# A change to a kernel

A Trainium2 kernel in raw Bass. Each change is traced through the code before it is run; then its result is given, and at the end why.

## The inputs

The reference program's inputs, by name, type and shape:

~~~text
L0_attn_query: float32 [1, 1024, 256]
L0_attn_kv_k: float32 [32, 128, 256]
L0_attn_kv_v: float32 [32, 128, 256]
L0_attn_Wq: float32 [256, 256]
L0_attn_Wo: float32 [256, 256]
L0_ffn_router_w: float32 [8, 256]
L0_ffn_w1: float32 [8, 256, 64]
L0_ffn_w2: float32 [8, 64, 256]
L0_ffn_w3: float32 [8, 256, 64]
L0_c: float32 [1, 256]
L0_wmod: float32 [256, 1536]
L1_attn_key: float32 [2, 256, 256]
L1_attn_value: float32 [2, 256, 256]
L1_attn_Wqkv: float32 [768, 256]
L1_attn_Wproj: float32 [256, 256]
L1_attn_bproj: float32 [256]
L1_ffn_ln1_w: float32 [256]
L1_ffn_ln2_w: float32 [256]
L1_ffn_wq: float32 [256, 2048]
L1_ffn_wk: float32 [256, 2048]
L1_ffn_wv: float32 [256, 2048]
L1_ffn_wo: float32 [2048, 256]
L1_ffn_gate_w: float32 [16, 256]
L1_ffn_eg_w: float32 [16, 176, 256]
L1_ffn_eu_w: float32 [16, 176, 256]
L1_ffn_ed_w: float32 [16, 256, 176]
L1_ffn_sg_w: float32 [352, 256]
L1_ffn_su_w: float32 [352, 256]
L1_ffn_sd_w: float32 [256, 352]
L1_c: float32 [1, 256]
L1_wmod: float32 [256, 1536]
~~~

## The kernel

This version passes the check below. Parts that the changes do not touch are left out, as marked.

~~~python
from contextlib import ExitStack
import numpy as np
import concourse.bass as bass
from concourse import mybir
F32 = mybir.dt.float32
BF16 = mybir.dt.bfloat16
F32R = mybir.dt.float32r
ALU = mybir.AluOpType
ACT = mybir.ActivationFunctionType
AX = mybir.AxisListType
P = 128
T = 1024
# ... lines 13 to 15 left out
H = 16
HD = 16
QH = 512
# ... lines 19 to 24 stand in the diff
        ctx.callback(self.end)
    def end(self):
        for s in self.cleared:
# ... lines 28 to 31 left out
    def sb(self, name, shape, dt=F32):
        return self.ctx.enter_context(self.nc.sbuf_tensor(f"{self.tag}_{name}", shape, dt))
    def sem(self, name):
        self.sems.append(self.nc.alloc_semaphore(name=f"{self.tag}_{name}"))
        return self.sems[-1]
    def block(self):
        return self.ctx.enter_context(self.nc.Block())
CLEARED = []
def send_rows(eng, strips, rows, sources, h, per_strip, loaded):
    at = HD * (h % 8)
    for n in strips:
        cols = slice(0, T) if per_strip is None else slice(n * per_strip, (n + 1) * per_strip)
        for m, src in enumerate(sources):
            row = STRIP * n + FIRST_ROW + HD * m
            eng.dma_start(rows[row:row + HD, :].bitcast(F32), src[at:at + HD, h // 8, cols].bitcast(F32)).then_inc(loaded, 16)
DIRECT = (H - 2, H - 1)
class Merge:
    PARTS = ((0, 8, 0), (8, DIRECT[0], 1))
# ... lines 50 to 58 stand in the diff
        self.w = sb("w", [P, DC, D])
        self.w_direct = sb("w_direct", [P, 2, D + 1])
        self.den4 = sb("den4", [P, 2, 4, P])
        self.den = sb("den", [P, 2, P])
        self.rec = sb("rec", [P, 2, P])
        self.rec_wide = sb("rec_wide", [P, T])
        self.rec_token = sb("rec_token", [P, self.STEPS])
        self.bias = sb("bias", [P, D]) if bias_dram is not None else None
        parts = range(len(self.PARTS))
        self.den_loaded, self.sums_loaded, self.den_steps, self.sum_steps = (
            [sem(f"{n}{i}") for i in parts] for n in ("den_loaded", "sums_loaded", "den_steps", "sum_steps"))
        self.rec_ready, self.rec_stored, self.wide_loaded, self.o_ready = (
            [sem(f"{n}{i}") for i in parts] for n in ("rec_ready", "rec_stored", "wide_loaded", "o_ready"))
        self.w_clear, self.w_loaded, self.w_gated, self.sel_ready = sem("w_clear"), sem("w_loaded"), sem("w_gated"), sem("sel_ready")
        self.out_full, self.out_free, self.token_ready = sem("out_full"), sem("out_free"), sem("token_ready")
        self.stats_done = sem("stats_done")
        self.bias_loaded, self.bias_scaled, self.bias_done = (
            (sem(n) for n in ("bias_loaded", "bias_scaled", "bias_done")) if bias_dram is not None else (None, None, None))
    def rows(self, n):
# ... lines 78 to 82 left out
    def place(self, lo, hi):
        n = 0 if lo < self.PARTS[0][1] else 1
        first = self.PARTS[n][0]
# ... lines 86 to 88 left out
    def load_weights(self, sp):
        for lo, hi in self.PIECES + ((DIRECT[0], H),):
            n, c, rows, den_rows = self.place(lo, hi)
# ... lines 92 to 95 left out
        h, half = u // 2, u % 2
# ... lines 97 to 107 left out
    def widen(self, sp, n):
# ... lines 109 to 111 left out
        for lo, hi in self.PIECES:
            if self.place(lo, hi)[0] == n:
                rows = self.place(lo, hi)[2]
                sp.dma_start(self.rec_wide[rows, :], self.den_dram[lo:hi, :].unsqueeze(0).broadcast_to([HD, hi - lo, T])).then_inc(self.wide_loaded[n], 16)
    def load_den(self, sp, lo, hi):
        n, c, rows, den_rows = self.place(lo, hi)
# ... lines 118 to 121 left out
    def load_sums(self, sp, lo, hi, strips):
        n, c, rows, den_rows = self.place(lo, hi)
# ... lines 124 to 127 left out
    def add_den(self, pool, n):
        rows = self.den_rows(n)
        pool.wait_ge(self.den_loaded[n], 16 * (1 + n))
        for g in (1, 2, 3):
            if g > 1:
                pool.wait_ge(self.den_steps[n], g - 1)
            first = self.den4[rows, n, 0, :] if g == 1 else self.den[rows, n, :]
            pool.tensor_tensor(self.den[rows, n, :], first, self.den4[rows, n, g, :], ALU.add).then_inc(self.den_steps[n], 1)
        pool.wait_ge(self.den_steps[n], 3)
    def add_sums(self, pool, n, strips):
        rows, c = self.rows(n), self.PARTS[n][2]
        pool.wait_ge(self.sums_loaded[n], 64 * (1 + n))
        for g in strips:
            if g > 1:
                pool.wait_ge(self.sum_steps[n], g - 1)
            first = self.o4[rows, c, 0, :] if g == 1 else self.o[rows, c, :]
            pool.tensor_tensor(self.o[rows, c, :], first, self.o4[rows, c, g, :], ALU.add).then_inc(self.sum_steps[n], 1)
        pool.wait_ge(self.sum_steps[n], strips[-1])
    def scale(self, pool, n):
        rows, c = self.rows(n), self.PARTS[n][2]
# ... lines 148 to 153 left out
    def gate_weights(self, pool):
        gate = self.gate.unsqueeze(1).broadcast_to([P, 2, D])
# ... lines 156 to 171 left out
    def reciprocals(self, dve, n):
        rows = self.den_rows(n)
# ... lines 174 to 179 left out
    def add_out(self, dve, k):
        bank = k % 4
# ... lines 182 to 195 left out
        dve.scalar_tensor_tensor(self.x[:, t, :], self.psum[:, bank, 0:D], self.rec_token[:, k:k + 1], self.x[:, t, :],
                                 ALU.mult, ALU.add).then_inc(self.out_free, 1)
# ... lines 198 to 203 left out
    def product(self, pe, k):
        bank = k % 4
        if k == 0:
            pe.wait_ge(self.s1_free, self.chunks)
# ... lines 208 to 211 left out
        if self.is_pair(k):
# ... lines 213 to 216 left out
            deep = self.rows(1)
            for a in range(2):
                token, out = slice((2 * i + a) * P, (2 * i + a + 1) * P), self.psum[:, bank, a * D:(a + 1) * D]
                pe.matmul(out, self.o[:, 0, token], self.w[:, 0, :], start=(a == 0), stop=False)
                mm = pe.matmul(out, self.o[deep, 1, token], self.w[deep, 1, :], start=False, stop=(a == 1))
# ... lines 222 to 227 stand in the diff
class Attention:
    def __init__(self, nc, ctx, psum, ident, ident_bf, tag, nkt, nb, o_dram, k_dram=None, v_dram=None, v_sb=None):
        self.nc, self.psum, self.ident, self.ident_bf, self.nkt, self.nb = nc, psum, ident, ident_bf, nkt, nb
        self.k_dram, self.v_dram, self.v_sb, self.o_dram = k_dram, v_dram, v_sb, o_dram
# ... lines 232 to 238 stand in the diff
        self.pring = 2 * self.group
        self.groups = nkt // self.group
        self.us = 2 * H
        self.chunks = self.us * self.steps
        self.early = 2
        self.long = self.groups >= 8
        self.room = room = Room(nc, ctx, tag, CLEARED)
        sb, sem = room.sb, room.sem
        if k_dram is not None:
            self.k_in = sb("k_in", [P, self.per_strip], F32)
            self.v_in = sb("v_in", [P, nkt * HD], F32)
        self.k_rows = sb("k_rows", [P, nb, self.per_strip], F32R)
        self.q_rows = sb("q_rows", [P, nb, T], F32R)
        self.v_ext = sb("v_ext", [P, nb, nkt, 32], F32)
        self.probs = sb("probs", [P, self.pring, QH], F32)
        self.o_out = sb("o_out", [P, 4, QH], F32)
        self.max_part = sb("max_part", [P, 2, 4, self.nch], F32)
        self.zeros = sb("zeros", [P, nkt * HD], F32)
# ... lines 257 to 263 stand in the diff
        self.k_set = sem("k_set")
        self.k_loaded = sem("k_loaded")
        self.k_high = sem("k_high")
        self.k_split = sem("k_split")
        self.q_loaded = [sem(f"q_loaded{b}") for b in range(nb)]
# ... lines 269 to 273 left out
        self.s1_full = sem("s1_full")
        self.s1_free = sem("s1_free")
        self.neg_ready = sem("neg_ready")
# ... lines 277 to 292 stand in the diff
    def steps_after(self, u, g):
        if self.groups >= 8:
            s = (u - 2 * DIRECT[1]) * self.groups + g - 6
# ... lines 296 to 298 left out
        s = (u - 2 * DIRECT[1]) * self.groups + g + 1
# ... lines 300 to 302 left out
    def bank_of(self, n):
        return 4 + n % self.ring
# ... lines 305 to 308 left out
    def load_first_k(self, sp):
        for piece in range(self.nch):
            for n in range(2):
                part = self.k_dram[0:HD, n * self.per_strip + piece * 512:n * self.per_strip + (piece + 1) * 512]
                sp.dma_start(self.k_in[STRIP * n + FIRST_ROW:STRIP * (n + 1), piece * 512:(piece + 1) * 512],
                             part.unsqueeze(0).broadcast_to([3, HD, 512])).then_inc(self.k_first[piece], 16)
# ... lines 315 to 337 left out
    def high_keys(self, pool, h):
        pool.wait_ge(self.k_loaded, 96 * h)
        pool.tensor_tensor(self.k_rows[:, h % self.nb, :], self.k_in[:, :], self.zeros[:, 0:1].broadcast_to([P, self.per_strip]),
                           ALU.add).then_inc(self.k_high, 1)
    def low_keys(self, pool, h):
        b = h % self.nb
        pool.wait_ge(self.k_high, h + self.nch)
        for s in range(2):
            low = slice(STRIP * s + LOW_K, STRIP * s + LOW_K + HD)
            pool.tensor_tensor(self.k_rows[low, b, :], self.k_in[low, :], self.k_rows[low, b, :],
                               ALU.subtract).then_inc(self.k_split, 1)
# ... lines 349 to 352 left out
    def copy_v(self, pool, h):
# ... lines 354 to 359 left out
        if h >= self.nb:
            pool.wait_ge(self.o_full, 2 * (h - self.nb + 1))
        z = self.zeros[:, :].rearrange("p (k d) -> p k d", d=HD)
        pool.tensor_tensor(self.v_ext[:, b, :, 0:HD], v, z, ALU.add).then_inc(self.v_ready, 1)
    def zero_maxima(self, sp, b):
        sp.wait_ge(self.zeros_ready, 1)
        zero = self.zeros[0:MROWS, 0:P].unsqueeze(1).broadcast_to([MROWS, TT, P])
        for first in (0, STRIP):
            sp.dma_start(self.q_rows[first:first + MROWS, b, :].bitcast(F32).rearrange("p (a n) -> p a n", n=P), zero).then_inc(self.q_loaded[b], 16)
    def clear_queries(self, pool):
# ... lines 370 to 376 stand in the diff
    def first_keys(self, pool):
        pool.memset(self.k_in[:, :], 1.0).then_inc(self.k_set, 1)
        pool.wait_ge(self.k_set, 1)
        pool.memset(self.zeros[:, :], 0.0).then_inc(self.zeros_ready, 1)
# ... lines 381 to 384 left out
    def make_pick(self, dve):
# ... lines 386 to 389 left out
        for first in (FIRST_ROW, LOW_K):
            dve.tensor_copy(high[:, :, first:first + HD], one.broadcast_to([HD, 2, HD])).then_inc(self.pick_ready, 1)
        dve.tensor_copy(low[:, :, LOW_K + HD:STRIP], one.broadcast_to([HD, 2, HD])).then_inc(self.pick_ready, 1)
    def prepare(self, block):
        @block.gpsimd
        def _(pool):
            pool.memset(self.zeros[:, :], 0.0).then_inc(self.zeros_ready, 1)
# ... lines 397 to 399 left out
    def run(self, block, load_q, load_kr, q_loads, merge, projection, stats, front=None, weights=None, low_weights=None):
        psum, nkt, nb, steps, groups, group, us = self.psum, self.nkt, self.nb, self.steps, self.groups, self.group, self.us
        q_rows, k_rows = self.q_rows, self.k_rows
        ahead = steps + self.shift
        raw = self.v_sb is None
# ... lines 405 to 409 left out
        def _(sp):
# ... lines 411 to 424 left out
            got = first_heads
            if raw:
                sp.wait_ge(self.v_ready, 1)
                self.load_v(sp, 1)
                for h in range(2, self.early + 1):
                    self.keys_split(sp, h - 1)
                    self.load_k(sp, h)
                    sp.wait_ge(self.v_ready, h)
# ... lines 433 to 438 stand in the diff
                    if got == 8:
                        if raw:
                            sp.wait_ge(projection.pool_low, 2)
# ... lines 442 to 448 stand in the diff
                    got += 1
                while sent < min(H, heads_split(u) + 1):
# ... lines 451 to 485 left out
        def _(pool):
            def split_max(u):
                n = u % 2
                if self.nch == 1:
                    pool.wait_ge(self.s1_free, (u + 1) * steps)
                else:
# ... lines 492 to 505 stand in the diff
            pool.wait_ge(self.turn_const, 1)
            merge.clear_weights(pool)
            if raw:
# ... lines 509 to 555 left out
        def _(pe):
            def first_wait(n):
                u, c = n // steps, n % steps
                if n >= 2:
                    pe.wait_ge(self.s1_free, n - 1)
                h = u // 2
                if raw and h == 0:
                    if c == 0:
                        pe.wait_ge(self.q_first, u + 1)
# ... lines 565 to 571 stand in the diff
                u, c = n // steps, n % steps
                b, half, (qt, ch) = (u // 2) % nb, u % 2, self.place(u, c)
                q0, k0 = half * QH + qt * P, ch * 512
                rows = self.strip_of(s)
                return pe.matmul(psum[:, 2 * (n % 2) + s, :], q_rows[rows, b, q0:q0 + P], k_rows[rows, b, k0:k0 + 512],
                                 start=True, stop=True)
            def bank_free(u, n):
                if n < self.ring:
                    u, n = u - 1, n + nkt + 1
                if u < 0:
                    return
# ... lines 583 to 605 stand in the diff
                for j in range(group * n, group * (n + 1)):
                    g, block_at = j % 4, (j % 2) * (nkt // 2) + j // 2
                    mm = pe.matmul(psum[32 * g:32 * g + 32, 7, cols], self.v_ext[:, b, block_at, :], self.probs[:, j % self.pring, cols],
# ... lines 609 to 631 stand in the diff
                    first_half(n, order[0])
                    first_half(n, order[1]).then_inc(self.s1_full, 1)
            def second(u, j):
                if j == self.turn_at and u + 1 < us:
# ... lines 636 to 681 left out
            def pick_queries(half, bank):
                cut = slice(half * QH, (half + 1) * QH)
# ... lines 684 to 736 left out
        def _(dve):
            def first_pass_chunk(n):
                u, c = n // steps, n % steps
                if self.nch == 1:
                    if c == 0 and u >= 2:
                        dve.wait_ge(self.max_ready, u - 1)
                    dve.wait_ge(self.s1_full, n + 1)
                    dve.tensor_reduce(self.neg_max[:, u % 2, c:c + 1], psum[:, 2 * (n % 2):2 * (n % 2) + 2, :], AX.XY, ALU.max,
                                      negate=True).then_inc(self.s1_free, 1)
# ... lines 746 to 748 left out
                dve.tensor_reduce(self.max_part[:, u % 2, qt, ch:ch + 1],
                                  psum[:, 2 * (n % 2):2 * (n % 2) + 2, :], AX.XY, ALU.max).then_inc(self.s1_free, 1)
                if c == steps - 1:
                    dve.wait_ge(self.s1_free, n + 1)
                    if u >= 2:
                        dve.wait_ge(self.max_ready, u - 1)
                    dve.tensor_reduce(self.neg_max[:, u % 2, :], self.max_part[:, u % 2, :, :], AX.X, ALU.max,
                                      negate=True).then_inc(self.neg_ready, 1)
            def take_sums(u):
                dve.wait_ge(self.pv_done, (u + 1) * groups)
# ... lines 759 to 770 stand in the diff
                    if n < self.chunks:
                        first_pass_chunk(n)
                    if s % 2 == 1:
# ... lines 774 to 776 left out
                if u == 4 and front is not None:
# ... lines 778 to 782 left out
            if not self.long:
                take_sums(us - 1)
# ... lines 785 to 788 left out
            dve.wait_ge(merge.stats_done, TT)
        @block.scalar
# ... lines 791 to 808 stand in the diff
            def put_first_queries(half, bank):
                act.wait_ge(self.q_set, 1)
                act.wait_ge(self.q_picked, half + 1)
                act.activation(q_rows[:, 0, half * QH:(half + 1) * QH], psum[:, bank, :],
                               ACT.Copy).then_inc(self.q_first, 1)
            if raw:
# ... lines 815 to 820 left out
            else:
# ... lines 822 to 825 left out
                load_q(act, (1,), q_rows[:, 0, :], 0, self.q_loaded[0])
                projection.high_keys(act)
                projection.chunk_done(act, 0)
                act.wait_ge(self.k_set, 1)
                load_kr(act, (1,), k_rows[:, 0, :], 0, self.q_loaded[0])
                projection.high_parts(act, 1)
# ... lines 832 to 854 stand in the diff
RMS_EPS = 1e-6
class LowWeights:
    def __init__(self, nc, ctx, router_dram, gate_dram, up_dram, down_dram):
        def sb(name, shape, dt=F32):
            return ctx.enter_context(nc.sbuf_tensor(f"low_{name}", shape, dt))
        def chunks(src):
            return src.rearrange("(c p) n -> p c n", p=P)
        self.drams = chunks(router_dram), chunks(gate_dram), chunks(up_dram), chunks(down_dram)
        self.router = sb("router", [P, DC, 8])
        self.up = sb("up", [P, 2, DC, 512], BF16)
        self.down_bf = sb("down_bf", [P, 4, D], BF16)
        self.down = sb("down", [P, 4, D], F32R)
    def semaphores(self, nc, ctx):
        room = Room(nc, ctx, "low_first", CLEARED)
        self.loaded, self.cast, self.wide = room.sem("loaded"), room.sem("cast"), room.sem("wide")
# ... lines 870 to 873 left out
    def load(self, sp, front):
        router, gate, up, down = self.drams
        sp.wait_ge(front.later_taken, 8)
        sp.dma_start(self.router[:, :, :], router).then_inc(self.loaded, 16)
        sp.dma_start(self.up_in[:, 0, :, :], gate).then_inc(self.loaded, 16)
# ... lines 879 to 892 left out
class Front:
    COL_BANK = 6
    ROWS = ((6, 0, 2, 5), (7, 0, 5, 5), (8, 0, 3, 7), (9, 0, 4, 7), (11, 1, 0, 6), (12, 1, 1, 6), (13, 1, 2, 4), (14, 1, 5, 4), (16, 1, 3, 7), (17, 1, 4, 7))
    def __init__(self, room, psum, space, ident, ident_bf, mod_col, mod_row, gates, x, h_t, wq):
        self.psum, self.ident, self.ident_bf, self.mod_col, self.mod_row, self.gates = psum, ident, ident_bf, mod_col, mod_row, gates
        self.x, self.h_t, self.wq = x, h_t, wq
        space = space[:, :, :, :].rearrange("p c g t -> p (c g t)")
        self.wmod = space[:, 0:24 * D].rearrange("p (l c n) -> p l c n", l=2, c=DC)
        self.xn = space[:, 24 * D:(24 + TT) * D].rearrange("p (t n) -> p t n", n=D)
        self.whole = space[:, 28 * D:32 * D]
        self.mod_flat = space[:, 24 * D:28 * D].rearrange("p (a n) -> p a n", n=D)
        sb, sem = room.sb, room.sem
        self.c = sb("c", [P, 2 * DC])
        self.c_exp = sb("c_exp", [P, 2 * DC])
        self.c_silu = sb("c_silu", [P, 2 * DC])
        self.c_wide = sb("c_wide", [P, 2 * DC, P])
        self.ones = sb("ones", [P, P])
        self.ones_bf = sb("ones_bf", [P, P], BF16)
        self.root = sb("root", [P, 1])
        self.stats = sb("stats", [P, TT, 6])
        self.mv = sb("mv", [P, TT, 2])
        self.var = sb("var", [P, TT])
        self.rstd = sb("rstd", [P, TT])
        self.shift = sb("shift", [P, TT])
        self.c_loaded, self.id_loaded, self.extra_loaded, self.wq_loaded = (sem(n) for n in ("c_loaded", "id_loaded", "extra_loaded", "wq_loaded"))
        self.x_loaded = [sem(f"x_loaded{i}") for i in range(2)]
        self.w_loaded = [sem(f"w_loaded{i}") for i in range(3)]
        self.exp_ready, self.silu_steps, self.ones_ready, self.wide_ready = (sem(n) for n in ("exp_ready", "silu_steps", "ones_ready", "wide_ready"))
        self.root_table, self.id_cast = sem("root_table"), sem("id_cast")
        self.cols_full, self.cols_taken, self.later_full, self.later_taken = (sem(n) for n in ("cols_full", "cols_taken", "later_full", "later_taken"))
        self.steps, self.var_ready, self.std_ready, self.rstd_ready = (sem(n) for n in ("steps", "var_ready", "std_ready", "rstd_ready"))
        self.even_ready, self.odd_ready, self.turned_x, self.h_taken = (sem(n) for n in ("even_ready", "odd_ready", "turned_x", "h_taken"))
        self.gate_steps = sem("gate_steps")
        self.h_dve, self.diagonals, self.columns = sem("h_dve"), sem("diagonals"), sem("columns")
        self.at_chunk = {row[0]: i for i, row in enumerate(self.ROWS)}
    def register(self, block, attention, c_dram, wmod_dram, ident_dram, x_dram, extra_dram, extra, wq_dram):
        first = 2 * D
# ... lines 930 to 1053 left out
        _, layer, v, bank = self.ROWS[at]
# ... lines 1055 to 1114 left out
def keep_busy(pe, psum, ident_bf, n, bank=7):
    for _ in range(n):
        pe.matmul(psum[:, bank, 0:P], ident_bf[:, :], ident_bf[:, :], start=True, stop=True)
class Normal:
    def __init__(self, r, xn=None):
        self.room = r
        self.mv = r.sb("mv", [P, TT, 2])
        self.var = r.sb("var", [P, TT])
        self.std = r.sb("std", [P, TT])
        self.rstd = r.sb("rstd", [P, TT])
        self.shift = r.sb("shift", [P, TT])
        self.xn = r.sb("xn", [P, TT, D]) if xn is None else xn
        self.steps, self.var_ready, self.std_ready, self.rstd_ready, self.shift_ready = (
            r.sem(n) for n in ("steps", "var_ready", "std_ready", "rstd_ready", "shift_ready"))
        self.even_ready, self.odd_ready, self.turned, self.h_act, self.h_dve = (
            r.sem(n) for n in ("even_ready", "odd_ready", "turned", "h_act", "h_dve"))
        self.next_loaded = r.sem("next_loaded")
# ... lines 1132 to 1134 left out
    def register(self, block, psum, x, stats, ident, ident_bf, scale_col, bias_col, h_t, loads=(), behind=20):
        mv, var, std, rstd, shift, xn = self.mv, self.var, self.std, self.rstd, self.shift, self.xn
        steps, var_ready, std_ready, rstd_ready, shift_ready = self.steps, self.var_ready, self.std_ready, self.rstd_ready, self.shift_ready
        even_ready, odd_ready, turned, h_act, h_dve, next_loaded = (
# ... lines 1139 to 1184 left out
class Projection:
    def __init__(self, room, psum, h_t, w, names, highs, lows, v_sb=None, whole=None):
        self.whole = whole
        self.psum, self.h_t, self.w, self.names, self.highs, self.lows, self.v_sb = psum, h_t, w, names, highs, lows, v_sb
        sem = room.sem
        self.full, self.high_done, self.low_done = sem("full"), sem("high_done"), sem("low_done")
        self.whole_done, self.pool_low = sem("whole_done"), sem("pool_low")
        self.v_full, self.v_taken = (sem("v_full"), sem("v_taken")) if v_sb is not None else (None, None)
        self.pieces = [(i, c, half) for c in range(DC) for i in range(len(highs)) for half in range(2)]
        self.tiles = TT if v_sb is not None else 0
# ... lines 1195 to 1199 left out
        i, c, half = self.pieces[n]
# ... lines 1201 to 1207 left out
        i, c, half = self.pieces[n]
        mm = pe.matmul(self.psum[:, 4 + n % 4, :], self.w[:, k, i, c * P:(c + 1) * P], self.h_t[:, k, half * 512:(half + 1) * 512],
                       start=(k == 0), stop=(k == DC - 1))
# ... lines 1211 to 1215 left out
    def high_and_whole(self, act):
        for half in range(2):
            n, cut = 2 + half, slice(half * 512, (half + 1) * 512)
# ... lines 1219 to 1221 left out
    def low_by_pool(self, pool):
        for half in range(2):
            cut = slice(half * 512, (half + 1) * 512)
# ... lines 1225 to 1248 left out
        for n, (i, chunk, half) in enumerate(self.pieces):
# ... lines 1250 to 1258 left out
    def low_parts(self, dve, chunks):
        for n, (i, c, half) in enumerate(self.pieces):
            if c not in chunks:
                continue
            cut = slice(half * 512, (half + 1) * 512)
# ... lines 1264 to 1295 left out
def experts_low(nc, psum, h_t, h_bf, scale_col, bias_col, weights, ident, ident_bf, gate, x, stats):
    ff, hid, n_exp, top = 64, 512, 8, 2
    mt = hid // P
    with ExitStack() as ctx:
# ... lines 1300 to 1315 left out
        add = r.sb("add", [P, 2, 2 * D])
        s_full, steps, less_ready, exp_ready, cw_ready, one_set, table_loaded = (
            r.sem(n) for n in ("s_full", "steps", "less_ready", "exp_ready", "cw_ready", "one_set", "table_loaded"))
        full, x1_done, x3_done, silu_done = (r.sem(n) for n in ("full", "x1_done", "x3_done", "silu_done"))
        hid_done, hw_done, turned, hid_hi, hid_lo = (r.sem(n) for n in ("hid_done", "hw_done", "turned", "hid_hi", "hid_lo"))
        y_full, add_done, x_done, stats_done, cast = (r.sem(n) for n in ("y_full", "add_done", "x_done", "stats_done", "cast"))
        block = r.block()
        normal.register(block, psum, x, stats, ident, ident_bf, scale_col, bias_col, h_t, behind=0)
# ... lines 1324 to 1458 left out
FH, FD = 16, 128
EXPERTS, TOP, HIDDEN = 16, 6, 176
# ... lines 1461 to 1463 left out
PARTS = [(0, 0), (0, 1), (1, 0)]
FF_SCALE = 1.0 / float(np.sqrt(np.float32(FD)))
class WideWeights:
    def __init__(self, nc, ctx, qk_dram, wv_dram, wo_dram):
        def sb(name, shape, dt=F32):
            return ctx.enter_context(nc.sbuf_tensor(f"wide_{name}", shape, dt))
        self.qk_dram, self.wv_dram, self.wo_dram = qk_dram, wv_dram, wo_dram
        self.wn = wn = 2 * DC * FD
        self.qk_in, self.wv_in, self.wo_in = sb("qk_in", [P, wn]), sb("wv_in", [P, wn]), sb("wo_in", [P, D])
        self.wqk = sb("wqk", [P, 2, 2, wn], F32R)
        self.wv = sb("wv", [P, 1, 2, wn], F32R)
        self.wo = sb("wo", [P, 2, 2, D], F32R)
        self.zero = sb("zero", [P, 1])
    def semaphores(self, nc, ctx):
        room = Room(nc, ctx, "wide_first", CLEARED)
# ... lines 1479 to 1487 left out
    def split_first(self, pool, n):
# ... lines 1489 to 1494 left out
        parts, par, src, size = ((self.wqk, 0, self.qk_in, self.wn), (self.wv, 0, self.wv_in, self.wn), (self.wo, 0, self.wo_in, D),
# ... lines 1496 to 1500 left out
def wide_attention(nc, psum, x, stats, scale_row, bias_row, scale_col, weights, mask_dram, ident, ident_bf, x2, rstd2, loads):
    qk_in, wv_in, wo_in, wqk, wv, wo, zero = weights.qk_in, weights.wv_in, weights.wo_in, weights.wqk, weights.wv, weights.wo, weights.zero
# ... lines 1503 to 1512 left out
    with ExitStack() as ctx:
# ... lines 1514 to 1522 left out
        neg_max = r.sb("neg_max", [P, TT])
# ... lines 1524 to 1534 left out
        steps, var_ready, std_ready, centred, y_ready, squared, rstd_ready = (
            r.sem(n) for n in ("steps", "var_ready", "std_ready", "centred", "y_ready", "squared", "rstd_ready"))
# ... lines 1537 to 1542 left out
        sc_full, max_ready, exp_done = r.sem("sc_full"), r.sem("max_ready"), r.sem("exp_done")
        turned, pt_hi, pt_lo = r.sem("turned"), r.sem("pt_hi"), r.sem("pt_lo")
# ... lines 1545 to 1626 left out
        def _(pe):
# ... lines 1628 to 1631 left out
            def project(it, count, what, h, part, bank=6):
# ... lines 1633 to 1638 left out
                for k in range(DC):
                    if what != "v":
                        cut, at = slice(part * 512, (part + 1) * 512), ("qk".index(what) * DC + k) * FD
# ... lines 1642 to 1932 left out
        s_full, steps, less_ready, exp_ready = (r.sem(n) for n in ("s_full", "steps", "less_ready", "exp_ready"))
# ... lines 1934 to 2178 left out
def adaln_two_layers(nc, i, out):
    CLEARED.clear()
    with ExitStack() as ctx:
        def sb(name, shape, dt=F32):
            return ctx.enter_context(nc.sbuf_tensor(name, shape, dt))
        def scratch(name, shape, dt=F32):
            return nc.dram_tensor(name, shape, dt, kind="Internal").ap()
        psum = ctx.enter_context(nc.psum_tensor("psum", [P, 8, 512], F32))
        x = sb("x", [P, TT, D])
        h_t = sb("h_t", [P, DC, T])
        ident = sb("ident", [P, P])
        ident_bf = sb("ident_bf", [P, P], BF16)
# ... lines 2191 to 2205 left out
        with ExitStack() as part:
            with ExitStack() as core:
# ... lines 2208 to 2215 left out
                wq = core.enter_context(nc.sbuf_tensor("wq", [P, DC, 1, D], F32))
# ... lines 2217 to 2225 left out
        with ExitStack() as part:
            weights = WideWeights(nc, part, i["wqk2"], i["wv2"], i["wo2"])
            with ExitStack() as core:
                weights.semaphores(nc, core)
                v_sb = core.enter_context(nc.sbuf_tensor("v_sb", [P, H, TT, HD], F32))
# ... lines 2231 to 2304 left out
~~~

## The check

Each version is built for the chip and then run in the instruction-level simulator with its race detector on. The run must end, and the outputs must be finite and agree with the reference within bounds. A version can fail by a data race, a semaphore race, a deadlock, NaN or inf, wrong values, a read of memory that it has not written, or a refusal by the build. The simulator fills memory that was never written with NaN and refuses most reads of bytes that still belong to an earlier tile.

## Change 1, to the kernel above

~~~diff
--- before.py
+++ after.py
@@ -19,6 +19,7 @@
 STRIP = 64
 MROWS = 3
 FIRST_ROW, LOW_K = 16, 32
+TURN_ROWS = STRIP + MROWS
 class Room:
     def __init__(self, nc, ctx, tag, cleared):
         self.nc, self.ctx, self.tag, self.cleared, self.sems = nc, ctx, tag, cleared, []
@@ -50,9 +51,9 @@
     PIECES = ((0, 8), (8, 12), (12, DIRECT[0]))
     STEPS = 20
     PAIRS = 12
-    def __init__(self, room, psum, ident, o_dram, den_dram, o_stored, o_full, o_out, s1_free, chunks, o, w_dram, gate, x, bias_dram=None):
+    def __init__(self, room, psum, ident, o_dram, den_dram, o_stored, o_half, o_full, o_out, s1_free, chunks, o, w_dram, gate, x, bias_dram=None):
         self.psum, self.ident, self.o_dram, self.den_dram, self.w_dram = psum, ident, o_dram, den_dram, w_dram
-        self.o_stored, self.o_full, self.o_out, self.s1_free, self.chunks = o_stored, o_full, o_out, s1_free, chunks
+        self.o_stored, self.o_half, self.o_full, self.o_out, self.s1_free, self.chunks = o_stored, o_half, o_full, o_out, s1_free, chunks
         self.o, self.gate, self.x, self.bias_dram = o, gate, x, bias_dram
         sb, sem = room.sb, room.sem
         self.o4 = sb("o4", [P, DC, 4, T])
@@ -222,6 +223,8 @@
             mm.then_inc(self.out_full, 1)
             return
         t, n = self.tile_of(k), int(k >= 8)
+        if self.o_half is not None:
+            pe.wait_ge(self.o_half, 2 * DIRECT[n] + t // 4 + 1)
         pe.wait_ge(self.o_full, 2 * DIRECT[n] + t // 4 + 1)
         pe.matmul(self.psum[:, bank, 0:D + 1], self.o_out[:, 2 * n + t // 4, (t % 4) * P:(t % 4 + 1) * P], self.w_direct[:, n, :],
                   start=True, stop=True).then_inc(self.out_full, 1)
@@ -232,7 +235,7 @@
         self.per_strip = nkt * P // 2
         self.steps = nkt // 2
         self.shift = 6
-        self.turn_at = nkt - (7 if nkt > 8 else 6)
+        self.turn_at = nkt - 6
         self.nch = nkt * P // 1024
         self.ring = 3
         self.group = 4
@@ -257,7 +260,10 @@
         self.one = sb("one", [P, 1], F32)
         self.neg_max = sb("neg_max", [P, 2, 4], F32)
         self.max_rest = sb("max_rest", [P, 4], F32)
-        self.max_bf = sb("max_bf", [P, 2, 4, MROWS], BF16)
+        self.max_bf = sb("max_bf", [P, 2, 4, 2, STRIP], BF16)
+        if not self.long:
+            self.q_max = sb("q_max", [P, 2, QH], F32R)
+            self.ident_r = sb("ident_r", [P, P], F32R)
         self.pick = sb("pick", [HD, 2, P], F32R)
         self.k_first = [sem(f"k_first{piece}") for piece in range(self.nch)]
         self.pick_set, self.pick_ready, self.q_picked, self.q_first = sem("pick_set"), sem("pick_ready"), sem("q_picked"), sem("q_first")
@@ -277,16 +283,17 @@
         self.max_steps = sem("max_steps")
         self.max_ready = sem("max_ready")
         self.turned = sem("turned")
-        self.row_ready, self.row_copied = sem("row_ready"), sem("row_copied")
+        self.row_ready, self.row_second = sem("row_ready"), sem("row_second")
         self.q_set = sem("q_set")
         self.turn_const = sem("turn_const")
         self.s2_full = sem("s2_full")
         self.exp_done = sem("exp_done")
         self.pv_done = sem("pv_done")
         self.o_full = sem("o_full")
+        self.half_done, self.o_half = sem("half_done"), sem("o_half")
         self.o_stored = [sem(f"o_stored{b}") for b in range(2)]
     def merging(self, den_dram, o, w_dram, gate, x, bias_dram=None):
-        return Merge(self.room, self.psum, self.ident, self.o_dram, den_dram, self.o_stored, self.o_full, self.o_out,
+        return Merge(self.room, self.psum, self.ident, self.o_dram, den_dram, self.o_stored, self.o_half if self.long else None, self.o_full, self.o_out,
                      self.s1_free, self.chunks, o, w_dram, gate, x, bias_dram)
     def out_buffer(self, u):
         return u - 2 * DIRECT[0] if u >= 2 * DIRECT[0] else u % 2
@@ -370,7 +377,7 @@
         pool.memset(self.q_rows[:, :, :].bitcast(F32), 0.0).then_inc(self.q_set, 1)
     def clear(self, pool):
         pool.memset(self.pick[:, :, :].bitcast(F32), 0.0).then_inc(self.pick_set, 1)
-        pool.memset(self.max_bf[:, :, :, :], 0.0).then_inc(self.turn_const, 1)
+        pool.memset(self.max_bf[:, :, :, :, :], 0.0).then_inc(self.turn_const, 1)
         pool.memset(self.v_ext[:, :, :, :], 0.0).then_inc(self.v_const, 1)
         pool.wait_ge(self.v_const, 1)
         pool.memset(self.v_ext[:, :, :, HD:HD + 1], 1.0).then_inc(self.v_const, 1)
@@ -433,6 +440,8 @@
                     self.load_v(sp, h)
             sent = self.early + 1 if raw else H
             for u in range(2 * DIRECT[0]):
+                if self.long:
+                    sp.wait_ge(self.o_half, u + 1)
                 sp.wait_ge(self.o_full, u + 1)
                 merge.store(sp, u)
                 if got < min(H, nb + (u + 1) // 2):
@@ -442,7 +451,7 @@
                         else:
                             projection.chunk_done(sp, 1)
                     load_q(sp, (0, 1), q_rows[:, got % nb, :], got, self.q_loaded[got % nb])
-                    if got >= nb:
+                    if got >= nb and self.long:
                         self.zero_maxima(sp, got % nb)
                     if not raw:
                         load_kr(sp, (0, 1), k_rows[:, got % nb, :], got, self.q_loaded[got % nb])
@@ -492,14 +501,17 @@
                     pool.wait_ge(self.neg_ready, u + 1)
                 if u >= 2:
                     pool.wait_ge(self.turned, u - 1)
-                bf, neg, rest, zero = self.max_bf[:, n, :, :], self.neg_max[:, n, :], self.max_rest[:, :], self.zeros[:, 0:4]
-                pool.tensor_tensor(bf[:, :, 0], neg, zero, ALU.add).then_inc(self.max_steps, 1)
+                bf = self.max_bf[:, n, :, :, :]
+                neg = self.neg_max[:, n, :].unsqueeze(2).broadcast_to([P, 4, 2])
+                rest = self.max_rest[:, :].unsqueeze(2).broadcast_to([P, 4, 2])
+                zero = self.zeros[:, 0:8].rearrange("p (t s) -> p t s", s=2)
+                pool.tensor_tensor(bf[:, :, :, 0], neg, zero, ALU.add).then_inc(self.max_steps, 1)
                 pool.wait_ge(self.max_steps, u * 3 + 1)
-                pool.tensor_tensor(rest, neg, bf[:, :, 0], ALU.subtract).then_inc(self.max_steps, 1)
+                pool.tensor_tensor(self.max_rest[:, :], self.neg_max[:, n, :], bf[:, :, 0, 0], ALU.subtract).then_inc(self.max_steps, 1)
                 pool.wait_ge(self.max_steps, u * 3 + 2)
-                pool.tensor_tensor(bf[:, :, 1], rest, zero, ALU.add).then_inc(self.max_steps, 1)
+                pool.tensor_tensor(bf[:, :, :, 1], rest, zero, ALU.add).then_inc(self.max_steps, 1)
                 pool.wait_ge(self.max_steps, u * 3 + 3)
-                pool.tensor_tensor(bf[:, :, 2], rest, bf[:, :, 1], ALU.subtract).then_inc(self.max_ready, 1)
+                pool.tensor_tensor(bf[:, :, :, 2], rest, bf[:, :, :, 1], ALU.subtract).then_inc(self.max_ready, 1)
                 pool.wait_ge(self.max_ready, u + 1)
             pool.wait_ge(self.zeros_ready, 1)
             pool.wait_ge(self.v_const, 2)
@@ -565,7 +577,7 @@
                     if u == 0 and c % 4 == 0:
                         pe.wait_ge(self.k_split, 2 * (c // 4 + 1))
                 elif c == 0 and u % 2 == 0:
-                    pe.wait_ge(self.q_loaded[h % nb], 16 * (q_loads * (h // nb + (0 if raw and h % nb == 0 else 1)) + 2 * (h // nb)))
+                    pe.wait_ge(self.q_loaded[h % nb], 16 * (q_loads * (h // nb + (0 if raw and h % nb == 0 else 1)) + (2 * (h // nb) if self.long else 0)))
                     if raw:
                         self.keys_split(pe, h)
             def first_half(n, s):
@@ -583,23 +595,30 @@
                 if n - self.ring == self.turn_at:
                     if u + 1 < us:
                         pe.wait_ge(self.row_ready, u + 2)
+                        if self.long:
+                            pe.wait_ge(self.row_second, u + 2)
                 else:
                     j = n - self.ring - (n - self.ring > self.turn_at)
                     pe.wait_ge(self.exp_done, u * nkt + j + 1)
             def turn_maxima(u):
-                bank = self.bank_of(self.turn_at)
+                b, half, bank = (u // 2) % nb, u % 2, self.bank_of(self.turn_at)
+                turned_rows = TURN_ROWS if self.long else P
                 bank_free(u - 1, self.turn_at)
                 if u == 0:
-                    pe.wait_ge(self.turn_const, 1)
+                    pe.wait_ge(self.turn_const, 1 if self.long else 2)
+                if not self.long:
+                    pe.matmul(psum[:, bank, :], self.ident_r[:, :], q_rows[:, b, half * QH:(half + 1) * QH], start=True, stop=False)
                 pe.wait_ge(self.max_ready, u + 1)
                 for t in range(4):
-                    mm = pe.matmul(psum[0:MROWS, bank, t * P:(t + 1) * P], self.max_bf[:, u % 2, t, :], self.ident_bf[:, :], start=True, stop=True)
+                    parts = self.max_bf[:, u % 2, t, :, :].rearrange("p s r -> p (s r)")
+                    mm = pe.matmul(psum[0:turned_rows, bank, t * P:(t + 1) * P], parts[:, 0:turned_rows], self.ident_bf[:, :],
+                                   start=self.long, stop=(self.long or t == 3))
                 mm.then_inc(self.turned, 1)
             def values_wait(u, n):
                 pe.wait_ge(self.exp_done, u * nkt + group * (n + 1))
                 if n == 0:
                     if u > 0:
-                        pe.wait_ge(self.o_full, u)
+                        pe.wait_ge(self.o_half if self.long else self.o_full, u)
                     pe.wait_ge(self.v_ready, u // 2 + 1)
             def values_part(u, n, cols, first, last):
                 b = (u // 2) % nb
@@ -609,23 +628,28 @@
                                    start=(j < 4 and first), stop=(j >= nkt - 4 and last))
                 if last:
                     mm.then_inc(self.pv_done, 1)
+                elif n == groups - 1:
+                    mm.then_inc(self.half_done, 1)
             def values_whole(u, n):
                 values_wait(u, n)
                 values_part(u, n, slice(0, QH), True, True)
             def values_half(u, n, half):
                 if half == 0:
                     values_wait(u, n)
+                elif n == 0 and u > 0:
+                    pe.wait_ge(self.o_full, u)
                 values_part(u, n, slice(half * (QH // 2), (half + 1) * (QH // 2)), half == 0, half == 1)
             def second_wait(u, j):
                 bank_free(u, self.filling(j))
                 if j == 0:
                     pe.wait_ge(self.row_ready, u + 1)
-                if j == 1:
-                    pe.wait_ge(self.row_copied, 16 * (u + 1))
+                if j == 1 and self.long:
+                    pe.wait_ge(self.row_second, u + 1)
             def second_chunk(u, j):
                 b, half, k0, rows = (u // 2) % nb, u % 2, (j // 2) * P, self.strip_of(j)
                 pe.matmul(psum[:, self.bank_of(self.filling(j)), :], k_rows[rows, b, k0:k0 + P],
-                          q_rows[rows, b, half * QH:(half + 1) * QH], start=True, stop=True).then_inc(self.s2_full, 1)
+                          q_rows[rows, b, half * QH:(half + 1) * QH] if self.long else self.q_max[rows, half, :],
+                          start=True, stop=True).then_inc(self.s2_full, 1)
             def first_pair(n, order):
                 if n < self.chunks:
                     first_wait(n)
@@ -759,12 +783,22 @@
                 if 2 <= u < 2 * DIRECT[1]:
                     dve.wait_ge(self.o_stored[u % 2], 16 * (u // 2))
                 dve.tensor_copy(self.o_out[:, self.out_buffer(u), :], psum[:, 7, :]).then_inc(self.o_full, 1)
+            if not self.long:
+                dve.tensor_copy(self.ident_r[:, :], self.ident[:, :]).then_inc(self.turn_const, 1)
             merge.select(dve)
             projection.low_parts(dve, (0,) if raw else (0, 1))
+            def put_second_row(u):
+                b, half, second = (u // 2) % nb, u % 2, slice(STRIP, STRIP + MROWS)
+                dve.wait_ge(self.turned, u + 1)
+                dve.tensor_copy(q_rows[second, b, half * QH:(half + 1) * QH], psum[second, self.bank_of(self.turn_at), :]).then_inc(self.row_second, 1)
             for n in range(ahead):
                 first_pass_chunk(n)
+                if n == steps + 2 and self.long:
+                    put_second_row(0)
             for u in range(us):
                 for s in range(steps):
+                    if s == self.turn_at // 2 and u + 1 < us and self.long:
+                        put_second_row(u + 1)
                     if s == 2 and u > 0 and not self.long:
                         take_sums(u - 1)
                     n = u * steps + s + ahead
@@ -791,18 +825,20 @@
         def _(act):
             def put_row(u):
                 act.wait_ge(self.turned, u + 1)
-                act.activation(rows_of_maxima(u, 0), psum[0:MROWS, self.bank_of(self.turn_at), :], ACT.Copy).then_inc(self.row_ready, 1)
-            def rows_of_maxima(u, first):
-                b, half = (u // 2) % nb, u % 2
-                return q_rows[first:first + MROWS, b, half * QH:(half + 1) * QH]
-            def copy_row(u):
-                act.wait_ge(self.row_ready, u + 1)
-                act.dma_start(rows_of_maxima(u, STRIP).bitcast(F32), rows_of_maxima(u, 0).bitcast(F32)).then_inc(self.row_copied, 16)
-            def take_sums(u):
-                act.wait_ge(self.pv_done, (u + 1) * groups)
-                if 2 <= u < 2 * DIRECT[1]:
+                b, half, bank = (u // 2) % nb, u % 2, self.bank_of(self.turn_at)
+                if self.long:
+                    act.activation(q_rows[0:MROWS, b, half * QH:(half + 1) * QH], psum[0:MROWS, bank, :], ACT.Copy).then_inc(self.row_ready, 1)
+                else:
+                    act.activation(self.q_max[:, half, :], psum[:, bank, :], ACT.Copy).then_inc(self.row_ready, 1)
+            def take_sums(u, half):
+                if half == 0 and u < us - 1:
+                    act.wait_ge(self.half_done, u + 1)
+                else:
+                    act.wait_ge(self.pv_done, (u + 1) * groups)
+                if half == 0 and 2 <= u < 2 * DIRECT[1]:
                     act.wait_ge(self.o_stored[u % 2], 16 * (u // 2))
-                act.activation(self.o_out[:, self.out_buffer(u), :], psum[:, 7, :], ACT.Copy).then_inc(self.o_full, 1)
+                cut = slice(half * (QH // 2), (half + 1) * (QH // 2))
+                act.activation(self.o_out[:, self.out_buffer(u), cut], psum[:, 7, cut], ACT.Copy).then_inc(self.o_full if half else self.o_half, 1)
             def load_table():
                 act.wait_ge(self.zeros_ready, 1)
                 act.activation(self.one[:, :], self.zeros[:, 0:1], ACT.Exp).then_inc(self.table_loaded, 1)
@@ -832,23 +868,21 @@
                 projection.values(act)
             act.wait_ge(self.table_loaded, 1)
             put_row(0)
-            copy_row(0)
             for u in range(us):
                 for j in range(nkt):
                     p = u * nkt + j
                     if j == self.turn_at and u + 1 < us:
                         put_row(u + 1)
-                    if j == self.turn_at + 1 and u + 1 < us:
-                        copy_row(u + 1)
-                    if j == group and u > 0 and self.long:
-                        take_sums(u - 1)
+                    if j in (group, group + 2) and u > 0 and self.long:
+                        take_sums(u - 1, (j - group) // 2)
                     act.wait_ge(self.s2_full, p + 1)
                     if p >= self.pring and p % group == 0:
                         act.wait_ge(self.pv_done, (p - self.pring) // group + 1)
                     act.activation(self.probs[:, p % self.pring, :], psum[:, self.bank_of(self.filling(j)), :],
                                    ACT.Exp).then_inc(self.exp_done, 1)
             if self.long:
-                take_sums(us - 1)
+                for half in range(2):
+                    take_sums(us - 1, half)
             act.activation(self.one[:, :], self.zeros[:, 0:1], ACT.Sqrt).then_inc(self.table_loaded, 1)
             act.wait_ge(self.table_loaded, 2)
 LN_EPS = 1e-5
~~~

### Trace

1. Hunks in order.
- `TURN_ROWS` = 64 + 3 = 67.
- `Merge` receives `o_half`; direct steps of `product` wait on it too.
- `turn_at` = nkt − 6; only nkt > 8 changes.
- `max_bf` becomes [P,2,4,2,64] bf16; the short instance (`groups` < 8) gains `q_max` and `ident_r`, both F32R.
- `row_copied` becomes `row_second`; `half_done` and `o_half` are new; the memset follows the new `max_bf` shape.
- SP waits on `o_half` when long; `zero_maxima` runs only when long.
- `split_max` writes the three parts into both strips.
- The `q_loaded` count drops `2 * (h // nb)` when short.
- `bank_free` waits on `row_second`; `turn_maxima` writes 67 partitions (long), or an identity matmul plus four accumulations (short).
- `values_wait` uses `o_half`; `values_part` increments `half_done`; `values_half` waits on `o_full`.
- `second_chunk` reads `q_max` when short.
- DVE fills `ident_r` and gains `put_second_row`, reading `psum[64:67, bank_of(turn_at)]`.
- ACT `put_row` writes `q_max` when short; `copy_row` and its DMA go; `take_sums` splits into two column halves of bank 7.

2. Numbers. Long requires nkt ≥ 32; take nkt = 32: `steps` 16, `groups` 8, `turn_at` 26, bank 4 + 26 % 3 = 6, `ahead` 22. Short, for nkt = 8: `turn_at` 2, bank 6, `groups` 2.

3. `max_bf` contents. The memset zeroes all of it. `bf[:, :, :, r]` has shape [P,4,2], matching the broadcasts of `neg` and `rest`; `zero` takes 8 columns of `zeros`, which has nkt·16. The `max_steps` counts stay three per u. Flattened `(s r)`, columns 0–2 and 64–66 hold the parts and the rest are zero. Reuse of slot `u % 2` is held by `pool.wait_ge(self.turned, u - 1)`. All operands are SBUF, legal for GpSimd.

4. Long `turn_maxima`. Each matmul has 67 output partitions from partition 0, `start=True, stop=True`, in disjoint columns; nothing accumulates. Rows 64–66 equal rows 0–2, which is what the removed DMA delivered.

5. Two readers of the turn bank. ACT `put_row` reads `psum[0:3, bank]` and DVE `put_second_row` reads `psum[64:67, bank]`; both wait only on `turned`. Do they collide? The Trainium skill, page "PSUM — Partial Sum Buffer", puts the collision at bank × quadrant and reports different quadrants of one bank as clean. These are quadrants 0 and 2. The refill at n − ring == `turn_at` waits on `row_ready` and `row_second` ≥ u + 2, which orders both reads before the next PE write. For the turn of u = 0, filling 2 uses the same bank 6; it follows j = 0 (`row_ready` ≥ 1) and j = 1 (`row_second` ≥ 1) on PE. The `q_rows[64:67]` write is read by strip 1 after the j == 1 wait; `strip_of` is left out.

6. Can DVE stall PE? `put_second_row(u+1)` is issued at s = 13, before chunk 16u + 35, and waits for the PE turn at j = 26. PE's `first_wait(n)` needs `s1_free` ≥ n − 1, so with DVE finished through chunk 16u + 34, PE may issue up to n = 16u + 36. `max_ready` ≥ u + 2 needs chunk 16u + 31, already done. The PE interleaving is left out. For `put_second_row(0)`, after n = 18, PE may run to n = 20 before the turn; where it turns is also left out. No cycle shows in the printed lines.

7. Short `turn_maxima`. `turn_const` now receives one increment from the GpSimd memset and one from the DVE copy into `ident_r`. PE waits for 2, which needs both. The GpSimd stream keeps `pool.wait_ge(self.turn_const, 1)`. Can either increment meet it? The memset is GpSimd's own earlier instruction, the DVE copy has no printed wait against it. If `clear` ran in an earlier block, the value is already 1 on entry and the DVE increment is simply unordered with that wait; where `clear` is called is left out. This is a possible semaphore race, not an established one. The accumulation: the identity matmul with `start=True` sets the bits over 512 columns and all quadrants, and the four `start=False` matmuls add in disjoint columns. Rows 0–2 and 64–66 of `q_rows` must be zero: `clear_queries` zeroes them, `send_rows` starts at row 16, and short `put_row` no longer writes them, so dropping `zero_maxima` and its count of 2 × 16 agrees. The read of `q_rows[:, b]` for u follows PE's `q_loaded` wait for that head, in PE's program order. `q_max[:, half]` is rewritten for u + 1 after `turned`, which follows the second chunks of u − 1 on PE, matmuls completing in program order. Whether a float32r pass through the identity preserves the values, the Trainium skill does not say.

8. `half_done`. In the last group, n = 7, `values_half(u, 7, 0)` has `last` False, so its final matmul increments `half_done`: one per u for u < 31. Then `values_half(u, 7, 1)` writes `psum[32g:32g+32, 7, 256:512]` for g = 0..3 and increments `pv_done`. ACT `take_sums(u, 0)` for u < 31 waits only `half_done` ≥ u + 1 and reads `psum[:, 7, 0:256]`, all four quadrants. It is issued at j = 4 of u + 1. Is it ordered after the half-1 matmuls? ACT's `pv_done` wait in the loop sits at p % 4 == 0 with value (p − 8)//4 + 1. For u = 0: at p = 32 it asks for 7, so group 6 only; at p = 36 it asks for 8, but that line comes after `take_sums(0, 0)` in the same trip. The `s2_full` wait before it is 36, chunk j = 3 of u = 1. Group 7 needs `exp_done` ≥ 32; whether PE issues its second half before chunk j = 3 is left out. The weaker wait only has an effect if that is not so, and then PE writes bank 7 while ACT reads it.

9. The next round, from printed lines. `values_wait(u+1, 0)` now waits only `o_half` ≥ u + 1 and `exp_done` ≥ 32(u+1) + 4. PE then writes `psum[.., 7, 0:256]` in all four quadrants. ACT issues `take_sums(u, 1)` at j = 6, reading `psum[:, 7, 256:512]`. For u = 0: ACT increments `o_half` at j = 4, runs Exp for p = 36 and 37, then reads half 1. Its preceding waits are `s2_full` ≥ 38 and `pv_done` ≥ 8; group 0 half 0 of u = 1 increments nothing. PE's `o_full` wait comes only before half 1. So no semaphore on these bank-7 instructions separates the PE write of columns 0–255 from the ACT read of columns 256–511; only an unseen placement among the second chunks could. The same skill page states that disjoint columns of one bank × quadrant still collide. The bytes are disjoint, the bank is not. The old code read the whole bank after `pv_done` and blocked PE until `o_full`.

10. Values in bank 7. Half 0 starts with `start=True` for j < 4, clearing bits per quadrant; half 1 has `first` False and overwrites where bits are clear, after `o_full` ≥ u. The data of half 1 survives the clear. `o_out` consumers wait on both `o_half` and `o_full`; the `o_stored` wait on half 0 precedes half 1 on ACT. At u = 31 both halves wait `pv_done` ≥ 256.

11. Weighing. The split of `take_sums` lets ACT read one half of bank 7 while PE writes the other, in steps 8 and 9, on every u of the long instance from u = 0. The `turn_const` wait is only possible and rests on omitted lines, as does any deadlock in step 6. The forecast is a PSUM bank conflict on bank 7, reported as a data race.

Verdict before the run: it fails with a data race (chance of passing: 30 in 100).

### Result

The version failed with a data race.

~~~text
PsumBankConflict: PSUM bank conflict (core 0): Activation READ(psum) and the earlier PE WRITE(psum) both use PSUM bank 7, partitions 0-31, and nothing orders them: the earlier instruction is PE instruction #443 and engine Activation is only synchronized with PE instructions through #440.
Prior Instruction I-1716 :  PE Matmult out=[dt.float32@psum_set+3840:[[4096, 32], [1, 256]]] in=[dt.float32@a0_probs_set+2304:[[4096, 128], [1, 256]], dt.float32@a0_v_ext_set+448:[[3072, 128], [1, 32]]] start_tensor_calc=False stop_tensor_calc=True tile_size=(128, 32) tile_position=(0, 0) 
Current Instruction I-9277 : ACT Activation wait:S[a0_half_done]>=1 out=[dt.float32@a0_o_out_set:[[2048, 128], [1, 256]]] in=[dt.float32@psum_set+3584:[[4096, 128], [1, 256]], 0, 1, 0] func=ActivationFunctionType.Copy  update:S[a0_o_half]++1
~~~

## Trying a fix

Step 8 found it: `psum_set+3840` is bank 7, column 256, the j = 28 second-half matmul (PE #443); the ACT read at `+3584` waits only `half_done`. Step 9's `o_half` wait needs the same cure: order whole-bank ownership by `pv_done` and `o_full`.

~~~diff
--- before.py
+++ after.py
@@ -291,5 +291,5 @@
         self.pv_done = sem("pv_done")
         self.o_full = sem("o_full")
-        self.half_done, self.o_half = sem("half_done"), sem("o_half")
+        self.o_half = sem("o_half")
         self.o_stored = [sem(f"o_stored{b}") for b in range(2)]
     def merging(self, den_dram, o, w_dram, gate, x, bias_dram=None):
@@ -619,5 +619,5 @@
                 if n == 0:
                     if u > 0:
-                        pe.wait_ge(self.o_half if self.long else self.o_full, u)
+                        pe.wait_ge(self.o_full, u)
                     pe.wait_ge(self.v_ready, u // 2 + 1)
             def values_part(u, n, cols, first, last):
@@ -629,6 +629,4 @@
                 if last:
                     mm.then_inc(self.pv_done, 1)
-                elif n == groups - 1:
-                    mm.then_inc(self.half_done, 1)
             def values_whole(u, n):
                 values_wait(u, n)
@@ -832,8 +830,5 @@
                     act.activation(self.q_max[:, half, :], psum[:, bank, :], ACT.Copy).then_inc(self.row_ready, 1)
             def take_sums(u, half):
-                if half == 0 and u < us - 1:
-                    act.wait_ge(self.half_done, u + 1)
-                else:
-                    act.wait_ge(self.pv_done, (u + 1) * groups)
+                act.wait_ge(self.pv_done, (u + 1) * groups)
                 if half == 0 and 2 <= u < 2 * DIRECT[1]:
                     act.wait_ge(self.o_stored[u % 2], 16 * (u // 2))
@@ -874,6 +869,7 @@
                     if j == self.turn_at and u + 1 < us:
                         put_row(u + 1)
-                    if j in (group, group + 2) and u > 0 and self.long:
-                        take_sums(u - 1, (j - group) // 2)
+                    if j == group and u > 0 and self.long:
+                        for half in range(2):
+                            take_sums(u - 1, half)
                     act.wait_ge(self.s2_full, p + 1)
                     if p >= self.pring and p % group == 0:
~~~

Both ACT halves now follow every PE write of bank 7 for that u, and the next round's first write follows both halves through `o_full`. Issuing both at `j == group` restores the place where the passing kernel produced `o_full`, so the stronger PE wait adds no new cycle there. What stays open is what the first fault may hide: the placement of `put_second_row`, and the short instance's `turn_const` count. These weigh more than the patch itself. Chance of passing: 77 in 100.

The patched version passed the check.

The run confirms that the reported conflict is gone and that nothing it hid fails in the simulator; the patched version was not run on a chip. The patch cures the fault by ordering. It gives up the overlap across bank 7: the halves remain, but `o_half` now frees nothing before `o_full`. The second `o_full` wait in `values_half` is redundant. Moving both halves to `j == group` was not tested alone.

## Why change 1 failed

The rule comes from the Trainium skill, page "PSUM — Partial Sum Buffer": two engines on one bank × quadrant collide even on disjoint columns. Before the change, `act.wait_ge(self.pv_done, (u + 1) * groups)` and PE's wait on `o_full` kept the two engines apart. By that page a chip raises `PSUM_COLLISION` and readers mostly get wrong data if the two overlap in time (not run).

The trace in hindsight. Step 8 decided it; it rested on the left-out PE issue order, which the message settles: #443 lies beyond #440. Three phrases are false. The first is in step 11, "on every u of the long instance"; at u = 31 both halves wait `pv_done` ≥ 256 and no round follows, so the range is u = 0 to 30. The second is "waits only" in step 9: `values_wait` at n == 0 also waits on `v_ready`, a count that the ACT read of bank 7 does not raise. The third is "waits only" in step 8: for u = 2 to 29 `take_sums(u, 0)` also waits on `o_stored[u % 2]`, which counts stores of earlier rounds and so does not cover the second-half matmuls of u. The possible second fault, step 9, also rests on the left-out PE issue order and was not reported (not run alone); the patched version lacks it, since `values_wait` waits on `o_full`. Steps 5, 6 and 7 rested on left-out lines. The patched version keeps the `turn_const` wait, `put_second_row` and the float32r identity pass, so the simulator accepts them there; that settles nothing about the chip.

To carry over. When the evacuation of a PSUM bank is split into column halves with a semaphore per half, check each half's read against the matmuls that write the other half in the same quadrants, in this round and the next. Between two engines, disjoint columns of one bank × quadrant give no protection.
